# A change to a kernel

A Trainium2 kernel in Tile for eight cores. Each change is traced through the code before it is run; then its result is given, and at the end why.

## The inputs

From the reference program:

~~~python
kernel_name = 'mk_hybrid_d1_jaxref_r8_ea57d9'
~~~

The reference program's inputs, by name, type and shape, before any split over the cores:

~~~text
L0_attn_a_x: bfloat16 [4, 512, 128]
L0_attn_a_log_Lam_real: bfloat16 [64]
L0_attn_a_Lam_imag: bfloat16 [64]
L0_attn_a_B_real: bfloat16 [64, 128]
L0_attn_a_B_imag: bfloat16 [64, 128]
L0_attn_a_C_real: bfloat16 [128, 64]
L0_attn_a_C_imag: bfloat16 [128, 64]
L0_attn_a_D: bfloat16 [128]
L0_attn_a_log_dt: bfloat16 [1]
L0_attn_a_W_out: bfloat16 [128, 128]
L0_attn_a_b_out: bfloat16 [128]
L0_attn_b_Wq: bfloat16 [128, 1024]
L0_attn_b_Wk: bfloat16 [128, 1024]
L0_attn_b_Wv: bfloat16 [128, 1024]
L0_attn_b_Wo: bfloat16 [1024, 128]
L0_attn_b_rel_bias_table: bfloat16 [32, 16]
L0_ffn_router_w: bfloat16 [8, 128]
L0_ffn_w_gate: bfloat16 [8, 128, 256]
L0_ffn_w_up: bfloat16 [8, 128, 256]
L0_ffn_w_down: bfloat16 [8, 256, 128]
~~~

## The kernel

This version passes the check below. Lines that stand in the diff are not repeated here, as marked.

~~~python
import math
from concourse import mybir, bass
from concourse.masks import make_identity
from concourse.libnrt import get_dma_mask_from_physical, logical_to_physical_core_id, PhysicalAddress
F = mybir.dt.float32
B = mybir.dt.bfloat16
A = mybir.AluOpType
AF = mybir.ActivationFunctionType
Pool = mybir.EngineType.Pool
G = [list(range(8))]
MAGIC = 12582912.0
PI = "L0_attn_a_"
PB = "L0_attn_b_"
PF = "L0_ffn_"
def input_shard_spec():
    return {
        PI + "x": (("core_a", "core_b"), None, None),
        PB + "Wq": (None, "hbm"),
        PB + "Wk": (None, "hbm"),
        PB + "Wv": (None, "hbm"),
        PB + "Wo": ("hbm", None),
        PB + "rel_bias_table": (None, "hbm"),
    }
def rev(ap):
    d = [list(x) for x in ap.ap]
    st, n = d[-1]
    d[-1] = [-st, n]
    return bass.AP(tensor=ap.tensor, offset=ap.offset + st * (n - 1), ap=d)
def bucket_ranges():
    def bucket(rel):
        b = 16 if rel > 0 else 0
        rp = abs(rel)
        if rp < 8:
            return b + rp
        v = 8 + int(math.log(rp / 8.0) / math.log(16.0) * 8 + 1e-6)
        return b + min(v, 15)
    out = []
    rel = -255
    while rel <= 255:
        b = bucket(rel)
        e = rel
        while e + 1 <= 255 and bucket(e + 1) == b:
            e += 1
        out.append((rel, e, b))
# ... lines 45 to 53 stand in the diff
        tc.tile_pool(name="psS", bufs=2, space=bass.MemoryType.PSUM) as psS,
        tc.tile_pool(name="psO", bufs=2, space=bass.MemoryType.PSUM) as psO,
        tc.tile_pool(name="psM", bufs=2, space=bass.MemoryType.PSUM) as psM,
        tc.tile_pool(name="dr", bufs=1, space=bass.MemoryType.DRAM) as dr,
        nc.allow_non_contiguous_dma(reason="small parameter loads"),
    ):
        T = lambda shape, dt, name: sb.tile(shape, dt, name=name)
# ... lines 61 to 71 stand in the diff
        bc = T([128, 128], B, "bc")
        cc_ = T([128, 128], B, "cc_")
        wo_ = T([128, 128], B, "wo_")
# ... lines 75 to 105 stand in the diff
        wo = T([128, 4, 128], B, "wo")
        nc.sync.dma_start(out=wq[:], in_=w(PB + "Wq")[:, :])
        nc.sync.dma_start(out=wk[:], in_=w(PB + "Wk")[:, :])
        nc.sync.dma_start(out=wv[:], in_=w(PB + "Wv")[:, :])
        nc.sync.dma_start(out=wo[:], in_=w(PB + "Wo")[:, :].rearrange("(c p) d -> p c d", p=128))
        ident = T([128, 128], B, "ident")
# ... lines 112 to 418 stand in the diff
                    ti = (2 + i) if r & 1 else (1 - i)
                    send(arm, 0, fin[:, r // 2, ti, :], y[:, i, :], 2)
                if r == 0:
                    cc.wait_inc(cc.sems[2], 192, acquire=[fin[:]])
        of = outs[0][:, :, :].rearrange("b (t p) d -> p b t d", p=128)
        nc.sync.dma_start(out=of[0:64], in_=fin[0:64])
        nc.scalar.dma_start(out=of[64:128], in_=fin[64:128])
~~~

## The check

Each version is built for the chip and then run in the instruction-level simulator with its race detector on. The run must end, and the outputs must be finite and agree with the reference within bounds. A version can fail by a data race, a semaphore race, a deadlock, NaN or inf, wrong values, a read of memory that it has not written, or a refusal by the build. The simulator fills memory that was never written with NaN and refuses most reads of bytes that still belong to an earlier tile. Tile gives a tile its slot at its first write; tiles of one tag take their slots in the order in which the code first writes them, while other ready work may be reordered; a deadlock over slots is found when the kernel is built.

## Change 1, to the kernel above

~~~diff
--- before.py
+++ after.py
@@ -45,9 +45,13 @@
         rel = e + 1
     return out
 def kernel(tc, ins, outs):
+    with tc.manual_schedule():
+        emit(tc, ins, outs)
+def emit(tc, ins, outs):
     nc = tc.nc
     V, S, PE, GP = nc.vector, nc.scalar, nc.tensor, nc.gpsimd
     w = lambda k: ins[k]
+    TWO_PI = 2 * math.pi
     with (
         tc.tile_pool(name="sb", bufs=1) as sb,
         tc.tile_pool(name="rot", bufs=2) as rot,
@@ -61,11 +65,7 @@
         bigps = lambda shape, dt=F: psS.tile(shape, dt, name="big", tag="big")
         ops = lambda shape, dt=F: psO.tile(shape, dt, name="o", tag="o")
         mps = lambda shape, dt=F: psM.tile(shape, dt, name="m", tag="m")
-        pid = nc.partition_id()
-        half = pid & 1
-        off = [half + 1, half * 3]
         xs = T([128, 4, 128], B, "xs")
-        nc.sync.dma_start(out=xs[:], in_=w(PI + "x")[0].rearrange("(t p) d -> p t d", p=128))
         lamr = T([128, 1], B, "lamr")
         lami = T([128, 1], B, "lami")
         ldt = T([128, 1], B, "ldt")
@@ -75,31 +75,30 @@
         dd = T([128, 1], B, "dd")
         bo = T([1, 128], B, "bo")
         rw8 = T([8, 128], B, "rw8")
-        for k in range(2):
-            nc.scalar.dma_start(out=lami[64 * k:64 * k + 64, :], in_=w(PI + "Lam_imag")[:].unsqueeze(1))
-            nc.gpsimd.dma_start(out=lamr[64 * k:64 * k + 64, :], in_=w(PI + "log_Lam_real")[:].unsqueeze(1))
+        tabT = T([16, 32], B, "tabT")
+        ctab = T([16, 1], B, "ctab")
+        nc.sync.dma_start(out=xs[:], in_=w(PI + "x")[0].rearrange("(t p) d -> p t d", p=128))
         nc.scalar.dma_start(out=ldt[:], in_=w(PI + "log_dt")[:].unsqueeze(0).to_broadcast([128, 1]))
+        def dup(name):
+            a = w(PI + name)[:]
+            return bass.AP(tensor=a.tensor, offset=a.offset, ap=[[0, 2], [1, 64], [1, 1]])
+        nc.scalar.dma_start(out=lami[:], in_=dup("Lam_imag"))
+        S.preload_act_table(AF.Ln)
+        nc.gpsimd.dma_start(out=lamr[:], in_=dup("log_Lam_real"))
         nc.sync.dma_start(out=bc[0:64, :], in_=w(PI + "B_real")[:, :])
         nc.sync.dma_start(out=bc[64:128, :], in_=w(PI + "B_imag")[:, :])
+        nc.sync.dma_start(out=wo_[:], in_=w(PI + "W_out")[:, :])
         nc.sync.dma_start(out=cc_[:, 0:64], in_=w(PI + "C_real")[:, :])
         nc.sync.dma_start(out=cc_[:, 64:128], in_=w(PI + "C_imag")[:, :])
-        nc.sync.dma_start(out=wo_[:], in_=w(PI + "W_out")[:, :])
-        nc.scalar.dma_start(out=dd[:], in_=w(PI + "D")[:].unsqueeze(1))
-        nc.scalar.dma_start(out=bo[:], in_=w(PI + "b_out")[:].unsqueeze(0))
+        nc.sync.dma_start(out=dd[:], in_=w(PI + "D")[:].unsqueeze(1))
+        nc.sync.dma_start(out=bo[:], in_=w(PI + "b_out")[:].unsqueeze(0))
         nc.sync.dma_start(out=rw8[:], in_=w(PF + "router_w")[:, :])
-        tabT = T([16, 32], B, "tabT")
-        ctab = T([16, 1], B, "ctab")
-        tb = w(PB + "rel_bias_table")
-        for v in range(2):
-            nc.gpsimd.dma_start(out=tabT[8 * v:8 * v + 8, :], in_=tb[:, :].rearrange("b h -> h b"))
-            r = half * 16 + 15 if v == 0 else half * (-16) + 31
-            nc.gpsimd.dma_start(out=ctab[8 * v:8 * v + 8, :], in_=tb[bass.ds(r, 1), :].rearrange("b h -> h b"))
         wg = T([128, 8, 256], B, "wg")
         wu = T([128, 8, 256], B, "wu")
         wd = T([128, 8, 2, 128], B, "wd")
-        nc.scalar.dma_start(out=wg[:], in_=w(PF + "w_gate")[:, :, :].rearrange("e d h -> d e h"))
-        nc.scalar.dma_start(out=wu[:], in_=w(PF + "w_up")[:, :, :].rearrange("e d h -> d e h"))
-        nc.scalar.dma_start(out=wd[:], in_=w(PF + "w_down")[:, :, :].rearrange("e (p t) d -> p e t d", t=2))
+        nc.sync.dma_start(out=wg[:], in_=w(PF + "w_gate")[:, :, :].rearrange("e d h -> d e h"))
+        nc.sync.dma_start(out=wu[:], in_=w(PF + "w_up")[:, :, :].rearrange("e d h -> d e h"))
+        nc.sync.dma_start(out=wd[:], in_=w(PF + "w_down")[:, :, :].rearrange("e (p t) d -> p e t d", t=2))
         wq = T([128, 512], B, "wq")
         wk = T([128, 512], B, "wk")
         wv = T([128, 512], B, "wv")
@@ -112,307 +111,437 @@
         make_identity(nc, ident[:])
         it = T([128, 512], F, "it")
         GP.iota(it[:], [[1, 512]], base=0, channel_multiplier=0, allow_small_or_imprecise_dtypes=True)
-        econ = T([128, 1], F, "econ")
-        V.memset(econ[:], math.e)
+        tb = w(PB + "rel_bias_table")[:, :]
+        for v in range(2):
+            nc.gpsimd.dma_start(out=tabT[8 * v:8 * v + 8, :], in_=tb.rearrange("b h -> h b"))
+        nc.gpsimd.dma_start(out=ctab[:], in_=bass.AP(tensor=tb.tensor, offset=tb.offset + 15 * 8, ap=[[128, 2], [1, 8], [1, 1]]))
+        pid = nc.partition_id()
+        half = pid & 1
+        off = [half + 1, half * 3]
+        sgn = half * 2 - 1
+        fin = T([128, 4, 4, 128], B, "fin")
+        V.memset(fin[:], 0.0)
+        ones1 = T([1, 128], B, "ones1")
+        V.memset(ones1[:], 1.0)
         nhalf = T([128, 4], F, "nhalf")
         V.memset(nhalf[:], -0.5)
-        sel = T([8, 8, 128], B, "sel")
-        GP.memset(sel[:], 1.0)
-        GP.affine_select(out=sel[:], in_=sel[:], pattern=[[1, 8], [0, 128]], compare_op=A.is_equal, fill=0.0, base=0, channel_multiplier=-1)
-        ones1 = T([1, 128], B, "ones1")
-        V.memset(ones1[:], 1.0)
-        S.preload_act_table(AF.Silu)
-        def ln_scale(src, n, nm):
-            st = T([128, n, 6], F, "st" + nm)
-            mv = T([128, n, 2], F, "mv" + nm)
-            rs = T([128, n], F, "rs" + nm)
-            for t in range(n):
-                V.bn_stats(st[:, t, :], src(t))
-                V.bn_aggr(mv[:, t, :], st[:, t, :])
-            ve = T([128, n], F, "ve" + nm)
-            V.tensor_scalar(ve[:], mv[:, :, 1], 1e-5, None, op0=A.add)
-            GP.tensor_tensor(rs[:], ve[:], nhalf[:, 0:n], op=A.pow)
-            return mv, rs
+        epsc = T([128, 1], F, "epsc")
+        V.memset(epsc[:], 1e-5)
+        hpi = T([128, 1], F, "hpi")
+        V.memset(hpi[:], math.pi / 2)
         dt = T([128, 1], F, "dt")
-        mg = T([128, 1], F, "mg")
+        ndt = T([128, 1], F, "ndt")
+        ea = T([128, 1], F, "ea")
         rho = T([128, 1], F, "rho")
         th = T([128, 1], F, "th")
         kk = T([128, 1], F, "kk")
         ft = T([128, 1], F, "ft")
-        GP.tensor_tensor(dt[:], econ[:], ldt[:], op=A.pow)
-        GP.tensor_tensor(mg[:], econ[:], lamr[:], op=A.pow)
-        V.tensor_scalar(mg[:], mg[:], dt[:], -1.0, op0=A.mult, op1=A.mult)
-        GP.tensor_tensor(rho[:], econ[:], mg[:], op=A.pow)
-        V.tensor_tensor(th[:], lami[:], dt[:], op=A.mult)
-        V.tensor_scalar(kk[:], th[:], 1.0 / (2 * math.pi), MAGIC, op0=A.mult, op1=A.add)
-        V.tensor_scalar(kk[:], kk[:], MAGIC, None, op0=A.subtract)
+        st1 = T([128, 4, 6], F, "st1")
+        mv1 = T([128, 4, 2], F, "mv1")
+        rs1 = T([128, 4], F, "rs1")
+        S.activation(dt[:], ldt[:], AF.Exp)
         c1 = 6.28125
         c2 = 0.0019350051879882812
-        c3 = 2 * math.pi - c1 - c2
-        for c in (c1, c2, c3):
-            V.scalar_tensor_tensor(th[:], kk[:], -c, th[:], op0=A.mult, op1=A.add)
-        V.tensor_scalar(ft[:], th[:], 1.0 / (2 * math.pi), None, op0=A.mult)
-        tabs = []
-        for nm, ph in (("sin", 0.0), ("cos", 0.25)):
-            g = T([128, 512], F, "g" + nm)
-            nr = T([128, 512], F, "n" + nm)
-            tab = T([128, 512], B, "t" + nm)
-            V.tensor_scalar(g[:], it[:], ft[:], ph, op0=A.mult, op1=A.add)
-            V.tensor_scalar(nr[:], g[:], MAGIC, MAGIC, op0=A.add, op1=A.subtract)
-            V.tensor_tensor(g[:], g[:], nr[:], op=A.subtract)
-            S.activation(tab[:], g[:], AF.Sin, scale=2 * math.pi * (1 - 1e-6))
-            tabs.append(tab)
-        sin, cos = tabs
+        c3 = TWO_PI - c1 - c2
+        V.tensor_tensor(th[:], lami[:], dt[:], op=A.mult)
+        V.bn_stats(st1[:, 0, :], xs[:, 0, :])
+        V.tensor_scalar(kk[:], th[:], 1.0 / TWO_PI, MAGIC, op0=A.mult, op1=A.add)
+        V.bn_stats(st1[:, 1, :], xs[:, 1, :])
+        V.tensor_scalar(kk[:], kk[:], MAGIC, None, op0=A.subtract)
+        V.bn_stats(st1[:, 2, :], xs[:, 2, :])
+        V.scalar_tensor_tensor(th[:], kk[:], -c1, th[:], op0=A.mult, op1=A.add)
+        V.bn_stats(st1[:, 3, :], xs[:, 3, :])
+        V.scalar_tensor_tensor(th[:], kk[:], -c2, th[:], op0=A.mult, op1=A.add)
+        V.bn_aggr(mv1[:, 0, :], st1[:, 0, :])
+        V.bn_aggr(mv1[:, 1, :], st1[:, 1, :])
+        V.scalar_tensor_tensor(th[:], kk[:], -c3, th[:], op0=A.mult, op1=A.add)
+        V.bn_aggr(mv1[:, 2, :], st1[:, 2, :])
+        V.bn_aggr(mv1[:, 3, :], st1[:, 3, :])
+        V.tensor_scalar(ft[:], th[:], 1.0 / TWO_PI, None, op0=A.mult)
+        V.tensor_scalar(ndt[:], dt[:], -1.0, None, op0=A.mult)
+        S.activation(ea[:], lamr[:], AF.Exp)
         bT = mps([128, 128], B)
         PE.transpose(bT[:], bc[:], ident[:])
+        S.activation(rs1[:], mv1[:, :, 1], AF.Ln, bias=epsc[:])
+        S.activation(rs1[:], rs1[:], AF.Exp, scale=-0.5)
+        S.activation(rho[:], ea[:], AF.Exp, scale=ndt[:])
+        nct = T([16, 1], F, "nct")
+        GP.tensor_scalar(nct[:], ctab[:], -1.0, None, op0=A.mult)
+        etab = T([16, 32], F, "etab")
+        S.activation(etab[:], tabT[:], AF.Exp, bias=nct[:])
         b1 = T([128, 128], B, "b1")
         b2 = T([128, 128], B, "b2")
-        V.tensor_scalar(b1[:], bT[:], dt[:], None, op0=A.mult)
-        V.tensor_copy(b2[:, 0:64], b1[:, 64:128])
-        V.tensor_scalar(b2[:, 64:128], b1[:, 0:64], -1.0, None, op0=A.mult)
+        S.activation(b1[:], bT[:], AF.Copy, scale=dt[:])
+        S.activation(b2[:, 0:64], bT[:, 64:128], AF.Copy, scale=dt[:])
+        S.activation(b2[:, 64:128], bT[:, 0:64], AF.Copy, scale=ndt[:])
+        S.preload_act_table(AF.Silu)
+        g = T([128, 512], F, "g")
+        nr = T([128, 512], F, "nr")
+        ph = T([128, 512], F, "ph")
+        pa_ = T([128, 512], F, "pa_")
+        sin = T([128, 512], B, "sin")
+        cos = T([128, 512], B, "cos")
+        V.tensor_scalar(g[:], it[:], ft[:], None, op0=A.mult)
+        V.tensor_scalar(nr[:], g[:], MAGIC, MAGIC, op0=A.add, op1=A.subtract)
+        V.tensor_tensor(ph[:], g[:], nr[:], op=A.subtract)
+        S.activation(sin[:], ph[:], AF.Sin, scale=TWO_PI * (1 - 1e-6))
+        xT = T([128, 512], B, "xT")
+        xtp = mps([128, 512], B)
+        xn1 = T([128, 4, 128], B, "xn1")
+        for t in range(4):
+            V.tensor_scalar(xn1[:, t, :], xs[:, t, :], mv1[:, t, 0:1], rs1[:, t:t + 1], op0=A.subtract, op1=A.mult)
+            PE.transpose(xtp[:, 128 * t:128 * t + 128], xn1[:, t, :], ident[:])
+        V.scalar_tensor_tensor(pa_[:], ph[:], -1.0, ph[:], op0=A.mult, op1=A.max)
+        V.tensor_copy(xT[:], xtp[:])
+        S.activation(cos[:], pa_[:], AF.Sin, scale=-TWO_PI * (1 - 1e-6), bias=hpi[:])
+        u = bigps([128, 2, 512])
+        PE.matmul(u[:, 1, :], b2[:], xT[:], start=True, stop=True)
+        PE.matmul(u[:, 0, :], b1[:], xT[:], start=True, stop=True)
+        woT = T([128, 128], B, "woT")
+        m3 = T([128, 128], B, "m3")
+        cA = T([128, 128], B, "cA")
+        cB = T([128, 128], B, "cB")
+        m12 = T([128, 2, 128], B, "m12")
+        rwT = T([128, 8], B, "rwT")
         wT = mps([128, 128], B)
         PE.transpose(wT[:], wo_[:], ident[:])
-        woT = T([128, 128], B, "woT")
         S.copy(woT[:], wT[:])
-        m3 = T([128, 128], B, "m3")
         ddf = T([128, 1], F, "ddf")
         GP.tensor_copy(ddf[:], dd[:])
-        GP.tensor_scalar(m3[:], woT[:], ddf[:], None, op0=A.mult)
-        cA = T([128, 128], B, "cA")
-        cB = T([128, 128], B, "cB")
         GP.tensor_copy(cA[:, 0:64], cc_[:, 0:64])
         GP.tensor_scalar(cA[:, 64:128], cc_[:, 64:128], -1.0, None, op0=A.mult)
-        GP.tensor_copy(cB[:, 0:64], cA[:, 64:128])
+        GP.tensor_scalar(cB[:, 0:64], cc_[:, 64:128], -1.0, None, op0=A.mult)
         GP.tensor_scalar(cB[:, 64:128], cc_[:, 0:64], -1.0, None, op0=A.mult)
-        m1 = T([128, 128], B, "m1")
-        m2 = T([128, 128], B, "m2")
+        S.activation(m3[:], wT[:], AF.Copy, scale=ddf[:])
         mp = mps([128, 2, 128])
         PE.matmul(mp[:, 0, :], cA[:], woT[:], start=True, stop=True)
         PE.matmul(mp[:, 1, :], cB[:], woT[:], start=True, stop=True)
-        S.copy(m1[:], mp[:, 0, :])
-        S.copy(m2[:], mp[:, 1, :])
+        S.copy(m12[:], mp[:])
         rwp = mps([128, 8], B)
         PE.transpose(rwp[:], rw8[:], ident[0:8, 0:8])
-        rwT = T([128, 8], B, "rwT")
         S.copy(rwT[:], rwp[:])
-        mv, rs = ln_scale(lambda t: xs[:, t, :], 4, "1")
-        xT = T([128, 512], B, "xT")
-        xtp = mps([128, 512], B)
-        for t in range(4):
-            xn = rot.tile([128, 128], B, name="xn")
-            V.tensor_scalar(xn[:], xs[:, t, :], mv[:, t, 0:1], rs[:, t:t + 1], op0=A.subtract, op1=A.mult)
-            PE.transpose(xtp[:, 128 * t:128 * t + 128], xn[:], ident[:])
-        V.tensor_copy(xT[:], xtp[:])
-        u = bigps([128, 2, 512])
-        PE.matmul(u[:, 0, :], b1[:], xT[:], start=True, stop=True)
-        PE.matmul(u[:, 1, :], b2[:], xT[:], start=True, stop=True)
-        ua = T([128, 512], F, "ua")
-        ub = T([128, 512], F, "ub")
+        xo = T([128, 2, 128], B, "xo")
+        for i in range(2):
+            GP.tensor_copy(xo[:, i, :], xT[:, bass.ds(off[i] * 128, 128)])
+        ua = T([128, 512], B, "ua")
+        ub = T([128, 512], B, "ub")
         z = T([128, 512], B, "z")
+        V.tensor_tensor(ub[:], u[:, 1, :], sin[:], op=A.mult)
         V.tensor_tensor(ua[:], u[:, 0, :], cos[:], op=A.mult)
-        V.tensor_tensor(ub[:], u[:, 1, :], sin[:], op=A.mult)
         V.tensor_tensor(ua[:], ua[:], ub[:], op=A.add)
         V.tensor_tensor_scan(z[:], rho[:, 0:1].to_broadcast([128, 512]), ua[:], 0.0, op0=A.mult, op1=A.add)
         x1 = T([128, 2, 128], F, "x1")
+        oo = [ops([128, 128]) for _ in range(2)]
+        zz = T([128, 2, 2, 128], B, "zz")
+        for i in range(2):
+            PE.matmul(oo[i][:], xo[:, i, :], m3[:], start=True, stop=False)
+            PE.matmul(oo[i][:], ones1[:], bo[:], start=False, stop=False)
         for i in range(2):
             sl = bass.ds(off[i] * 128, 128)
-            zc = rot.tile([128, 128], B, name="zc")
-            zs = rot.tile([128, 128], B, name="zs")
-            xo = rot.tile([128, 128], B, name="xo")
-            V.tensor_tensor(zc[:], cos[:, sl], z[:, sl], op=A.mult)
-            V.tensor_tensor(zs[:], sin[:, sl], z[:, sl], op=A.mult)
-            V.tensor_copy(xo[:], xT[:, sl])
-            o = ops([128, 128])
-            PE.matmul(o[:], zc[:], m1[:], start=True, stop=False)
-            PE.matmul(o[:], zs[:], m2[:], start=False, stop=False)
-            PE.matmul(o[:], xo[:], m3[:], start=False, stop=False)
-            PE.matmul(o[:], ones1[:], bo[:], start=False, stop=True)
-            V.tensor_tensor(x1[:, i, :].unsqueeze(1), o[:].unsqueeze(1), xs[:, bass.ds(off[i], 1), :], op=A.add)
-        def moe(xin, out, nm, out_dt):
-            mv, rs = ln_scale(lambda t: xin[:, t, :], 2, "m" + nm)
-            hi = T([128, 2, 128], B, "hi" + nm)
-            lo = T([128, 2, 128], B, "lo" + nm)
+            V.tensor_tensor(zz[:, i, 0, :], cos[:, sl], z[:, sl], op=A.mult)
+            V.tensor_tensor(zz[:, i, 1, :], sin[:, sl], z[:, sl], op=A.mult)
+            PE.matmul(oo[i][:], zz[:, i, 0, :], m12[:, 0, :], start=False, stop=False)
+            PE.matmul(oo[i][:], zz[:, i, 1, :], m12[:, 1, :], start=False, stop=True)
+        for i in range(2):
+            V.tensor_tensor(x1[:, i, :].unsqueeze(1), oo[i][:].unsqueeze(1), xs[:, bass.ds(off[i], 1), :], op=A.add)
+        sel = T([8, 8, 128], B, "sel")
+        GP.memset(sel[:], 1.0)
+        GP.affine_select(out=sel[:], in_=sel[:], pattern=[[1, 8], [0, 128]], compare_op=A.is_equal, fill=0.0, base=0, channel_multiplier=-1)
+        ebs = T([16, 3, 256], B, "ebs")
+        eb = T([16, 512], B, "eb")
+        tt = T([128, 2, 8, 3, 128], B, "tt")
+        ebd = dr.tile([2, 24, 256], B, name="ebd")
+        def rel_tables():
+            GP.memset(ebs[:], 0.0)
+            for lo_, hi_, b in bucket_ranges():
+                GP.tensor_copy(eb[:, 255 - hi_:255 - lo_ + 1], etab[:, b:b + 1].to_broadcast([16, hi_ - lo_ + 1]))
+            for ei, e in enumerate((-1, 0, 1)):
+                GP.tensor_copy(ebs[:, ei, 0:255], eb[:, bass.ds(sgn * (128 * e) + 128, 255)])
+            nc.sync.dma_start(out=ebd[:].rearrange("v (h e) r -> (v h) (e r)", e=3), in_=ebs[:].rearrange("p e r -> p (e r)"))
+            for p in range(2):
+                v = half if p == 0 else 1 - half
+                src = ebd[bass.ds(v, 1)]
+                ap = bass.AP(tensor=src.tensor, offset=src.offset, ap=[[1, 128], [256, 24], [1, 128]])
+                nc.sync.dma_start(out=tt[:, p].rearrange("k h e j -> k (h e) j"), in_=ap)
+        def ln_stats(xin, nm):
+            st = T([128, 2, 6], F, "st" + nm)
+            mv = T([128, 2, 2], F, "mv" + nm)
+            ve = T([128, 2], F, "ve" + nm)
+            rs = T([128, 2], F, "rs" + nm)
+            xc = T([128, 2, 128], F, "xc" + nm)
+            for i in range(2):
+                V.bn_stats(st[:, i, :], xin[:, i, :])
+            for i in range(2):
+                V.bn_aggr(mv[:, i, :], st[:, i, :])
+            V.tensor_scalar(ve[:], mv[:, :, 1], 1e-5, None, op0=A.add)
+            GP.tensor_tensor(rs[:], ve[:], nhalf[:, 0:2], op=A.pow)
+            for i in range(2):
+                V.tensor_scalar(xc[:, i, :], xin[:, i, :], mv[:, i, 0:1], None, op0=A.subtract)
+            return xc, rs
+        def moe(xin, out, nm, after_stats=None, before_b=None):
+            S.preload_act_table(AF.Silu)
+            xc, rs = ln_stats(xin, "m" + nm)
+            if after_stats:
+                after_stats()
+            hl = T([128, 2, 2, 128], B, "hl" + nm)
             tp = mps([128, 2, 2, 128], B)
             hT = T([128, 2, 2, 128], B, "hT" + nm)
             for i in range(2):
-                xf = rot.tile([128, 128], F, name="xf")
-                V.tensor_scalar(xf[:], xin[:, i, :], mv[:, i, 0:1], rs[:, i:i + 1], op0=A.subtract, op1=A.mult)
-                V.tensor_copy(hi[:, i, :], xf[:])
-                V.tensor_tensor(lo[:, i, :], xf[:], hi[:, i, :], op=A.subtract)
-                PE.transpose(tp[:, 0, i, :], hi[:, i, :], ident[:])
-                PE.transpose(tp[:, 1, i, :], lo[:, i, :], ident[:])
-            V.tensor_copy(hT[:], tp[:])
+                V.tensor_scalar(hl[:, 0, i, :], xc[:, i, :], rs[:, i:i + 1], None, op0=A.mult)
+            for i in range(2):
+                V.scalar_tensor_tensor(hl[:, 1, i, :], xc[:, i, :], rs[:, i:i + 1], hl[:, 0, i, :], op0=A.mult, op1=A.subtract)
+            for k in range(2):
+                for i in range(2):
+                    PE.transpose(tp[:, k, i, :], hl[:, k, i, :], ident[:])
+                S.copy(hT[:, k], tp[:, k])
+            xT_ = hT[:, 0].rearrange("p i t -> p (i t)")
+            G_, U_ = [None] * 4, [None] * 4
+            slu = T([128, 4, 2, 2, 256], B, "slu" + nm)
+            h = T([128, 4, 2, 2, 256], B, "h" + nm)
+            usb = T([128, 4, 2, 256], B, "usb" + nm)
+            xg = T([128, 8, 256], B, "xg" + nm)
+            def gate(j):
+                G_[j] = bigps([128, 2, 2, 256])
+                for e in range(2):
+                    for t in range(2):
+                        PE.matmul(G_[j][:, e, t, :], wg[:, 2 * j + e, t::2], xT_, start=True, stop=True)
+            def up(j):
+                U_[j] = bigps([128, 2, 2, 256])
+                for e in (1, 0):
+                    for t in range(2):
+                        PE.matmul(U_[j][:, e, t, :], wu[:, 2 * j + e, t::2], xg[:, 2 * j + e, :], start=True, stop=True)
+            acc = [ops([128, 128]) for _ in range(2)]
+            def down(j):
+                for e in range(2):
+                    for i in range(2):
+                        for t in range(2):
+                            PE.matmul(acc[i][:], h[:, j, e, t, 128 * i:128 * i + 128], wd[:, 2 * j + e, t, :],
+                                      start=(j == 0 and e == 0 and t == 0), stop=(j == 3 and e == 1 and t == 1))
+            gate(0)
             lg = mps([128, 2, 8])
             for i in range(2):
-                PE.matmul(lg[:, i, :], hT[:, 0, i, :], rwT[:], start=True, stop=False)
-                PE.matmul(lg[:, i, :], hT[:, 1, i, :], rwT[:], start=False, stop=True)
+                for k in range(2):
+                    PE.matmul(lg[:, i, :], hT[:, k, i, :], rwT[:], start=(k == 0), stop=(k == 1))
+            gate(1)
             sg = T([128, 2, 8], F, "sg" + nm)
             m8 = T([128, 2, 8], F, "m8" + nm)
             sm = T([128, 2, 8], F, "sm" + nm)
             sr = T([128, 2], F, "sr" + nm)
             ge = T([128, 2, 8], B, "ge" + nm)
             S.activation(sg[:], lg[:], AF.Tanh, scale=0.5)
-            V.tensor_scalar(sg[:], sg[:], 0.5, 0.5, op0=A.mult, op1=A.add)
+            for j in range(2):
+                S.activation(slu[:, j], G_[j][:], AF.Silu)
             for i in range(2):
                 V.max(m8[:, i, :], lg[:, i, :])
+            V.tensor_scalar(sg[:], sg[:], 1.0, None, op0=A.add)
+            for i in range(2):
                 V.scalar_tensor_tensor(sm[:, i, :], lg[:, i, :], m8[:, i, 1:2], sg[:, i, :], op0=A.is_ge, op1=A.mult, accum_out=sr[:, i:i + 1])
-            V.tensor_scalar(sr[:], sr[:], 1e-10, None, op0=A.add)
+            V.tensor_scalar(sr[:], sr[:], 2e-10, None, op0=A.add)
             V.reciprocal(sr[:], sr[:])
+            for i in range(2):
+                V.tensor_scalar(ge[:, i, :], sm[:, i, :], sr[:, i:i + 1], None, op0=A.mult)
+            gate(2)
+            S.activation(slu[:, 2], G_[2][:], AF.Silu)
             gp = mps([8, 2, 128], B)
             for i in range(2):
-                V.tensor_scalar(ge[:, i, :], sm[:, i, :], sr[:, i:i + 1], None, op0=A.mult)
                 PE.transpose(gp[:, i, :], ge[:, i, :], ident[:])
             geT = T([8, 256], B, "geT" + nm)
             V.tensor_copy(geT[:], gp[:].rearrange("e i t -> e (i t)"))
-            xg = T([128, 8, 256], B, "xg" + nm)
-            for q in range(2):
-                gb = bigps([128, 4, 256])
-                for e in range(4):
-                    PE.matmul(gb[:, e, :], sel[:, 4 * q + e, :], geT[:], start=True, stop=True)
-                V.tensor_tensor(xg[:, 4 * q:4 * q + 4, :], gb[:], hT[:, 0].rearrange("p i t -> p (i t)").unsqueeze(1).to_broadcast([128, 4, 256]), op=A.mult)
-            acc = [ops([128, 128]) for _ in range(2)]
-            xT_ = hT[:, 0].rearrange("p i t -> p (i t)")
-            for e in range(8):
-                gu = bigps([128, 2, 2, 256])
-                for t in range(2):
-                    PE.matmul(gu[:, 0, t, :], wg[:, e, t::2], xT_, start=True, stop=True)
-                for t in range(2):
-                    PE.matmul(gu[:, 1, t, :], wu[:, e, t::2], xg[:, e, :], start=True, stop=True)
-                sl_ = rot.tile([128, 2, 256], B, name="sl_")
-                h = rot.tile([128, 2, 256], B, name="h")
-                S.activation(sl_[:], gu[:, 0], AF.Silu)
-                V.tensor_tensor(h[:], gu[:, 1], sl_[:], op=A.mult)
-                for i in range(2):
-                    for t in range(2):
-                        PE.matmul(acc[i][:], h[:, t, 128 * i:128 * i + 128], wd[:, e, t, :], start=(e == 0 and t == 0), stop=(e == 7 and t == 1))
+            gate(3)
+            S.activation(slu[:, 3], G_[3][:], AF.Silu)
+            def chunk(j):
+                gb = mps([128, 2, 256])
+                for e in range(2):
+                    PE.matmul(gb[:, e, :], sel[:, 2 * j + e, :], geT[:], start=True, stop=True)
+                V.tensor_tensor(xg[:, 2 * j:2 * j + 2, :], gb[:], xT_.unsqueeze(1).to_broadcast([128, 2, 256]), op=A.mult)
+            def glue(j):
+                S.copy(usb[:, j], U_[j][:, 1])
+                eng = GP if j in (0, 1) else V
+                if eng is GP:
+                    GP.tensor_tensor(h[:, j, 1], usb[:, j], slu[:, j, 1], op=A.mult)
+                V.tensor_tensor(h[:, j, 0], U_[j][:, 0], slu[:, j, 0], op=A.mult)
+                if eng is V:
+                    V.tensor_tensor(h[:, j, 1], usb[:, j], slu[:, j, 1], op=A.mult)
+            chunk(0)
+            chunk(1)
+            up(0)
+            chunk(2)
+            glue(0)
+            up(1)
+            chunk(3)
+            glue(1)
+            up(2)
+            down(0)
+            glue(2)
+            up(3)
+            down(1)
+            glue(3)
+            down(2)
+            down(3)
             for i in range(2):
                 V.tensor_tensor(out[:, i, :], xin[:, i, :], acc[i][:], op=A.add)
-        ctf = T([16, 1], F, "ctf")
-        GP.tensor_copy(ctf[:], ctab[:])
-        tdf = T([16, 32], F, "tdf")
-        GP.tensor_scalar(tdf[:], tabT[:], ctf[:], None, op0=A.subtract)
-        etab = T([16, 32], F, "etab")
-        GP.tensor_tensor(etab[:], econ[0:16, 0:1].to_broadcast([16, 32]), tdf[:], op=A.pow)
-        eb = T([16, 512], B, "eb")
-        for lo_, hi_, b in bucket_ranges():
-            GP.tensor_copy(eb[:, 255 - hi_:255 - lo_ + 1], etab[:, b:b + 1].to_broadcast([16, hi_ - lo_ + 1]))
-        ebs = T([16, 3, 256], B, "ebs")
-        GP.memset(ebs[:], 0.0)
-        sgn = half * 2 - 1
-        for ei, e in enumerate((-1, 0, 1)):
-            V.tensor_copy(ebs[:, ei, 0:255], eb[:, bass.ds(sgn * (128 * e) + 128, 255)])
-        ebd = dr.tile([2, 24, 256], B, name="ebd")
-        nc.gpsimd.dma_start(out=ebd[:].rearrange("v (h e) r -> (v h) (e r)", e=3), in_=ebs[:].rearrange("p e r -> p (e r)"))
-        tt = T([128, 2, 8, 3, 128], B, "tt")
-        for p in range(2):
-            src = ebd[p]
-            ap = bass.AP(tensor=src.tensor, offset=src.offset, ap=[[1, 128], [256, 24], [1, 128]])
-            nc.sync.dma_start(out=tt[:, p].rearrange("k h e j -> k (h e) j"), in_=ap)
-        xr = T([128, 2, 128], B, "xr")
+        xsend = T([128, 2, 2, 128], B, "xsend")
+        xr = T([128, 2, 2, 128], B, "xr")
         prem = T([128, 2, 128], B, "prem")
-        fin = T([128, 4, 4, 128], B, "fin")
-        GP.memset(fin[:], 0.0)
+        vv = T([128, 4, 8, 65], B, "vv")
         with tc.collective(replica_groups=G, shared_outs=[xr[:], prem[:], fin[:]], sems=3) as cc:
             def send(arm, dst_rank, o_, i_, sem):
                 r = arm.logical % 8
-                ph = logical_to_physical_core_id(arm.logical - r + dst_rank, arm.node_id_4)
-                pa = PhysicalAddress.from_phys(ph)
+                ph_ = logical_to_physical_core_id(arm.logical - r + dst_rank, arm.node_id_4)
+                pa = PhysicalAddress.from_phys(ph_)
                 cc.remote_dma(o_, i_, remote_sem=cc.sems[sem], pid=pa.pnc, routing_id=pa.rid,
-                              dma_engine_mask=get_dma_mask_from_physical(int(arm) % 128, ph))
+                              dma_engine_mask=get_dma_mask_from_physical(int(arm) % 128, ph_))
+            def bg():
+                rel_tables()
+                GP.memset(vv[:, :, :, 64:65], 1.0)
             x2 = T([128, 2, 128], F, "x2")
-            moe(x1, x2, "a", F)
-            mv, rs = ln_scale(lambda t: x2[:, t, :], 2, "3")
-            xa = T([128, 2, 128], B, "xa")
+            moe(x1, x2, "a", after_stats=bg)
+            S.preload_act_table(AF.Exp)
+            xc, rs = ln_stats(x2, "3")
+            xn3 = T([128, 2, 128], B, "xn3")
             tp = mps([128, 2, 128], B)
             for i in range(2):
-                xn = rot.tile([128, 128], B, name="xn")
-                V.tensor_scalar(xn[:], x2[:, i, :], mv[:, i, 0:1], rs[:, i:i + 1], op0=A.subtract, op1=A.mult)
-                PE.transpose(tp[:, i, :], xn[:], ident[:])
-            V.tensor_copy(xa[:], tp[:])
+                V.tensor_scalar(xn3[:, i, :], xc[:, i, :], rs[:, i:i + 1], None, op0=A.mult)
+                PE.transpose(tp[:, i, :], xn3[:, i, :], ident[:])
+            S.copy(xsend[:, :, 0, :], tp[:])
+            V.tensor_copy(xsend[:, :, 1, :], rev(tp[:]))
             for arm in tc.SwitchCoreId([Pool], n=256):
                 for i in range(2):
-                    send(arm, (arm.logical % 8) ^ 1, xr[:, 1 - i, :], xa[:, i, :], 0)
+                    send(arm, (arm.logical % 8) ^ 1, xr[:, 1 - i], xsend[:, i], 0)
             cc.wait_inc(cc.sems[0], 32, acquire=[xr[:]])
-            src = [xr[:].rearrange("p i t -> p (i t)"), xa[:].rearrange("p i t -> p (i t)")]
-            xrv = T([128, 2, 128], B, "xrv")
-            xav = T([128, 2, 128], B, "xav")
-            V.tensor_copy(xav[:], rev(xa[:]))
-            V.tensor_copy(xrv[:], rev(xr[:]))
-            srv = [xrv, xav]
+            src = [xr, xsend]
             qT = T([128, 4, 512], B, "qT")
             kT = T([128, 4, 512], B, "kT")
-            vv = T([128, 4, 8, 65], B, "vv")
-            GP.memset(vv[:, :, :, 64:65], 1.0)
-            for s in (1, 0):
-                for wt, dst in ((wq, qT), (wk, kT)):
-                    pp = bigps([128, 4, 256])
-                    for c in range(4):
-                        PE.matmul(pp[:, c, :], wt[:, 128 * c:128 * c + 128], src[s] if wt is wq else srv[s][:].rearrange("p i t -> p (i t)"), start=True, stop=True)
-                    if wt is wq:
-                        V.tensor_copy(dst[:, :, 256 * s:256 * s + 256], pp[:])
-                    else:
-                        S.copy(dst[:, :, 256 * s:256 * s + 256], pp[:])
-                pp = bigps([128, 2, 512])
+            def proj_qk(wt, dst, s, which, cp, alloc):
+                for c2 in range(2):
+                    pp = alloc([128, 2, 256])
+                    for c in range(2):
+                        PE.matmul(pp[:, c, :], wt[:, 256 * c2 + 128 * c:256 * c2 + 128 * c + 128], src[s][:, :, which, :], start=True, stop=True)
+                    cp(dst[:, 2 * c2:2 * c2 + 2, 256 * s:256 * s + 256], pp[:])
+            def proj_v(s):
                 for i in range(2):
-                    PE.matmul(pp[:, i, :], srv[s][:, i, :], wv[:], start=True, stop=True)
-                V.tensor_copy(vv[:, 2 * s:2 * s + 2, :, 0:64], pp[:].rearrange("p i (h d) -> p i h d", d=64))
+                    pp = mps([128, 512])
+                    PE.matmul(pp[:], src[s][:, i, 1, :], wv[:], start=True, stop=True)
+                    V.tensor_copy(vv[:, 2 * s + i, :, 0:64], pp[:].rearrange("p (h d) -> p h d", d=64))
+            proj_qk(wq, qT, 1, 0, S.copy, mps)
+            proj_qk(wk, kT, 1, 1, V.tensor_copy, ops)
+            P = [[T([128, 2, 4, 256], B, "P%d%d" % (p, hp)) for hp in range(4)] for p in range(2)]
+            sp_ = {}
+            def scores(p, g_, hp):
+                sp = bigps([128, 2, 2, 256])
+                for k_ in range(2):
+                    ks = 2 * g_ + k_
+                    for a in range(2):
+                        PE.matmul(sp[:, a, k_, :], kT[64 * a:64 * a + 64, hp, 128 * ks:128 * ks + 128],
+                                  qT[64 * a:64 * a + 64, hp, 256 * p:256 * p + 256], start=True, stop=True)
+                S.activation(P[p][hp][:, :, 2 * g_:2 * g_ + 2, :], sp[:], AF.Exp)
+            def bias(p, g_, hp, eng):
+                for k_ in range(2):
+                    ks = 2 * g_ + k_
+                    qs = [q for q in (2 * p, 2 * p + 1) if abs(q - ks) <= 1]
+                    if not qs:
+                        continue
+                    n = len(qs) * 128
+                    c0 = (qs[0] - 2 * p) * 128
+                    e0 = (qs[0] - ks + 1) * 128
+                    tv = tt[:, p, 2 * hp:2 * hp + 2].rearrange("p h e j -> p h (e j)")[:, :, e0:e0 + n]
+                    pv = P[p][hp][:, :, ks, c0:c0 + n]
+                    eng.tensor_tensor(pv, pv, tv, op=A.mult)
+            oo = {}
+            ot = [T([128, 4, 256], B, "ot%d" % p) for p in range(2)]
+            def pv(p, hp):
+                if hp % 2 == 0:
+                    oo[p] = [ops([128, 4, 65]) for _ in range(2)]
+                for a in range(2):
+                    for qt in range(2):
+                        for ks in range(4):
+                            PE.matmul(oo[p][qt][:, 2 * (hp % 2) + a, :], P[p][hp][:, a, ks, 128 * qt:128 * qt + 128],
+                                      vv[:, ks, 2 * hp + a, :], start=(ks == 0), stop=(ks == 3))
+            on_ = {}
+            def norm(p, hg):
+                for qt in range(2):
+                    rc = rot.tile([128, 4], F, name="rc")
+                    on_[p, hg, qt] = on = T([128, 4, 64], B, "on%d%d%d" % (p, hg, qt))
+                    V.reciprocal(rc[:], oo[p][qt][:, :, 64])
+                    V.tensor_tensor(on[:], oo[p][qt][:, :, 0:64], rc[:].unsqueeze(2).to_broadcast([128, 4, 64]), op=A.mult)
+            def otr(p, hg):
+                tp = mps([128, 2, 2, 128], B)
+                for qt in range(2):
+                    for c in range(2):
+                        PE.transpose(tp[:, c, qt, :], on_[p, hg, qt][:].rearrange("p h d -> p (h d)")[:, 128 * c:128 * c + 128], ident[:])
+                V.tensor_copy(ot[p][:, 2 * hg:2 * hg + 2, :], tp[:].rearrange("p c q t -> p c (q t)"))
             part = T([128, 2, 128], B, "part")
             pown = T([128, 2, 128], F, "pown")
-            for p in range(2):
-                ot = T([128, 4, 256], B, "ot%d" % p)
-                for hg in range(2):
-                    oo = [ops([128, 4, 65]) for _ in range(2)]
-                    for hh in range(2):
-                        hp = 2 * hg + hh
-                        P = rot.tile([128, 2, 4, 256], B, name="P")
-                        for g in range(2):
-                            sp = bigps([128, 2, 2, 256])
-                            for kk_ in range(2):
-                                ks = 2 * g + kk_
-                                for a in range(2):
-                                    PE.matmul(sp[:, a, kk_, :], kT[64 * a:64 * a + 64, hp, 128 * ks:128 * ks + 128],
-                                              qT[64 * a:64 * a + 64, hp, 256 * p:256 * p + 256], start=True, stop=True)
-                            S.activation(P[:, :, 2 * g:2 * g + 2, :], sp[:], AF.Exp)
-                            for kk_ in range(2):
-                                ks = 2 * g + kk_
-                                qs = [q for q in (2 * p, 2 * p + 1) if abs(q - ks) <= 1]
-                                if not qs:
-                                    continue
-                                n = len(qs) * 128
-                                c0 = (qs[0] - 2 * p) * 128
-                                e0 = (qs[0] - ks + 1) * 128
-                                tv = tt[:, p, 2 * hp:2 * hp + 2].rearrange("p h e j -> p h (e j)")[:, :, e0:e0 + n]
-                                V.tensor_tensor(P[:, :, ks, c0:c0 + n], P[:, :, ks, c0:c0 + n], tv, op=A.mult)
-                        for a in range(2):
-                            for qt in range(2):
-                                for ks in range(4):
-                                    PE.matmul(oo[qt][:, 2 * hh + a, :], P[:, a, ks, 128 * qt:128 * qt + 128], vv[:, ks, 2 * hp + a, :], start=(ks == 0), stop=(ks == 3))
-                    for qt in range(2):
-                        rc = rot.tile([128, 4], F, name="rc")
-                        on = rot.tile([128, 4, 64], B, name="on")
-                        V.reciprocal(rc[:], oo[qt][:, :, 64])
-                        V.tensor_tensor(on[:], oo[qt][:, :, 0:64], rc[:].unsqueeze(2).to_broadcast([128, 4, 64]), op=A.mult)
-                        tp = mps([128, 2, 128], B)
-                        for c in range(2):
-                            PE.transpose(tp[:, c, :], on[:].rearrange("p h d -> p (h d)")[:, 128 * c:128 * c + 128], ident[:])
-                        V.tensor_copy(ot[:, 2 * hg:2 * hg + 2, 128 * qt:128 * qt + 128], tp[:])
+            def wproj(p):
+                fo = mps([128, 2, 128])
                 for i in range(2):
-                    fo = mps([128, 128])
                     for c in range(4):
-                        PE.matmul(fo[:], ot[:, c, 128 * i:128 * i + 128], wo[:, c, :], start=(c == 0), stop=(c == 3))
-                    if p == 0:
-                        V.tensor_copy(part[:, i, :], fo[:])
-                    else:
-                        V.tensor_tensor(pown[:, i, :], fo[:], x2[:, i, :], op=A.add)
+                        PE.matmul(fo[:, i, :], ot[p][:, c, 128 * i:128 * i + 128], wo[:, c, :], start=(c == 0), stop=(c == 3))
                 if p == 0:
-                    for arm in tc.SwitchCoreId([Pool], n=256):
-                        for i in range(2):
-                            send(arm, (arm.logical % 8) ^ 1, prem[:, 1 - i, :], part[:, i, :], 1)
+                    V.tensor_copy(part[:], fo[:])
+                else:
+                    V.tensor_tensor(pown[:], fo[:], x2[:], op=A.add)
+            scores(1, 1, 0)
+            scores(1, 1, 1)
+            proj_v(1)
+            proj_qk(wq, qT, 0, 0, V.tensor_copy, mps)
+            scores(1, 1, 2)
+            for hp in range(3):
+                bias(1, 1, hp, GP)
+            proj_qk(wk, kT, 0, 1, V.tensor_copy, mps)
+            scores(1, 1, 3)
+            bias(1, 1, 3, GP)
+            scores(0, 1, 0)
+            proj_v(0)
+            scores(0, 1, 1)
+            bias(0, 1, 0, V)
+            scores(0, 1, 2)
+            bias(0, 1, 1, V)
+            scores(0, 1, 3)
+            bias(0, 1, 2, V)
+            scores(0, 0, 0)
+            bias(0, 1, 3, V)
+            scores(0, 0, 1)
+            bias(0, 0, 0, V)
+            scores(0, 0, 2)
+            pv(0, 0)
+            bias(0, 0, 1, V)
+            scores(0, 0, 3)
+            pv(0, 1)
+            bias(0, 0, 2, V)
+            norm(0, 0)
+            scores(1, 0, 0)
+            pv(0, 2)
+            otr(0, 0)
+            bias(0, 0, 3, V)
+            scores(1, 0, 1)
+            pv(0, 3)
+            bias(1, 0, 0, V)
+            norm(0, 1)
+            scores(1, 0, 2)
+            pv(1, 0)
+            otr(0, 1)
+            wproj(0)
+            for arm in tc.SwitchCoreId([Pool], n=256):
+                for i in range(2):
+                    send(arm, (arm.logical % 8) ^ 1, prem[:, 1 - i, :], part[:, i, :], 1)
+            bias(1, 0, 1, V)
+            scores(1, 0, 3)
+            pv(1, 1)
+            bias(1, 0, 2, V)
+            norm(1, 0)
+            pv(1, 2)
+            otr(1, 0)
+            bias(1, 0, 3, V)
+            pv(1, 3)
+            norm(1, 1)
+            otr(1, 1)
+            wproj(1)
             cc.wait_inc(cc.sems[1], 32, acquire=[prem[:]])
             x3 = T([128, 2, 128], F, "x3")
             V.tensor_tensor(x3[:], pown[:], prem[:], op=A.add)
             y = T([128, 2, 128], B, "y")
-            moe(x3, y, "b", B)
+            moe(x3, y, "b")
             for arm in tc.SwitchCoreId([Pool], n=256):
                 r = arm.logical % 8
                 for i in range(2):
~~~

### Trace

1. The hunks in order.
 - `kernel` now calls `emit` under `tc.manual_schedule()`.
 - The partition-id expressions move down.
 - `lami` and `lamr` are loaded with `dup`, and loads move between queues.
 - `tabT` and `ctab` load later, `ctab` through a hand-built AP. `fin` is cleared on V.
 - `dt`, `rho`, `rs1` and `etab` now use S Exp/Ln. `cos` comes from `pa_`.
 - `m12` replaces `m1` and `m2`; `ua` and `ub` become bf16.
 - `rel_tables` runs inside the first `moe` and selects its DRAM row by `v`.
 - `moe` is pipelined over pairs of experts.
 - `xsend`/`xr` become [128,2,2,128].
 - Attention is split into helpers in a written order, with `P` in eight tiles.

2. Can the written order block on a "big" slot? One tile is 4 KiB, two banks, two slots. `u` takes 0, G0 takes 1, and G1 takes 0 after `u`'s two V reads. G2 needs G0: `S.activation(slu[:, j], G_[j][:], AF.Silu)` for j=0,1 precedes `gate(2)`. G3 needs G1, read there too. U0 needs G2 and U1 needs G3, both read above. U2 needs U0: `glue(0)` stands before `up(1)`. U3 needs U1: `glue(1)` precedes `up(2)`. Each `scores` call reads its own tile at once. No slot waits on later code.

3. Tag "o", two banks. The S4 pair is read by the `x1` additions before `acc`. `acc` is first written in `down(0)` and read at the end of `moe`, then `proj_qk(..., ops)` uses two tiles and copies each. `pv(0, 0)` opens a pair; `pv(0, 2)` needs it free, and `norm(0, 0)` is earlier. `pv(1, 0)` follows `norm(0, 1)`, `pv(1, 2)` follows `norm(1, 0)`, and the second `acc` follows `norm(1, 1)`. It closes.

4. Tag "m", two banks. The order is bT, xtp, wT, mp, rwp, tp, lg, gp, four `gb`, and so on. wT takes bT's slot after `b1` and `b2` are read; rwp takes wT's after `woT` and `m3`, both written before it. gp takes tp's after the `hT` copies. `gb` 0 takes lg's after the `scalar_tensor_tensor` pair. Later `proj`, `otr` and `wproj` tiles are evacuated in the same call. Eight banks in all: 4+2+2.

5. Are accumulation groups broken by a neighbour's start? By the Trainium skill's PSUM page, a first matmul clears bits over the whole bank × quadrants. `oo[0]` and `oo[1]` interleave, but each has its own bank. `acc[0]` and `acc[1]` likewise; the first touch of each is e=0,t=0 with start. In `lg` and `fo`, group i=0 ends before i=1 starts. In `pv` the four `ks` of one column group are consecutive. In `scores`, row tile a writes bank a, so two row tiles never meet in a bank. It closes.

6. Same-bank engine pairs: `tp` is read by `S.copy(xsend[:, :, 0, :], tp[:])` and V's reversed copy, `lg` by S and V. Tile serialises a same-bank pair within a tensor. `U_[j][:, 1]` on S and `U_[j][:, 0]` on V are different banks.

7. Is every `P` block written before `pv`? `pv(0, 0)` needs scores and biases (0,1,0) and (0,0,0): all precede. `pv(0, 2)` needs `bias(0, 0, 2, V)`, two calls earlier. `pv(0, 3)` follows `bias(0, 0, 3, V)`. `pv(1, 1)` follows `bias(1, 0, 1, V)`; `pv(1, 3)` follows `bias(1, 0, 3, V)`. kT and qT for s=1 exist before `scores(1, 1, 0)`, for q of s=0 before `scores(0, 1, 0)`, for k of s=0 likewise. `vv` has both halves and the ones column from `bg` before `pv(0, 0)`. `bias(0, 1, hp)` touches ks=2 only, as |1-3|=2.

8. Do the relative tables keep their values? Before: half=0 gives v0 row 15, v1 row 31; half=1 swaps them, and p reads `ebd[p]`. Now `ctab` starts at 15*8 with step 128 = 16 rows of 8, so v0 is row 15, v1 row 31. `v = half if p == 0 else 1 - half` gives p0 row 31 for half=1 and row 15 for half=0. They agree. The windows start at 0, 128 or 256 and end at most at 511; `eb` columns 0..510 are written. `tt` reaches r = 254 at most. The GP dynamic slices read SBUF only. `offset=src.offset` must carry the register term; if it did not, values would be wrong. How the builder holds that term is not printed.

9. Shapes: `ctab[:]` is [16,1] and its source is [2,8,1]; `lami[:]` is [128,1] against [2,64,1]. Element counts 16 and 128 agree, in row order. `src[s][:, :, which, :]` is [128,2,128] against an output of [128,256], both 256 columns. No printed line shows that rank must match, but this is a residual build risk. The source with step 0 is a broadcast, which the DMA page permits.

10. Arithmetic. rho = exp(-dt·exp(lamr)), as before. rs1 = exp(-0.5·ln(var+1e-5)). `b2` has bT columns 64..127 times dt and 0..63 times -dt, as before. cos: π/2 − 2π|ph| lies in [−π/2, π/2], and equals cos(2πph). `sg` is doubled and its epsilon is 2e-10, so the ratio stays. `ua`/`ub` in bf16 add rounding of about 0.4%, the level `z` had already; a router near-tie could flip, but nothing makes it likely.

11. Legality: GP operands are all SBUF: `usb`, `slu`, `P`, `tt`, `xT`, `ctab`, `cc_`. S reads bT, wT and mp in PSUM. V takes one PSUM tensor per instruction. Copy with a [128,1] scale is a scale operand of ACTIVATE. All two-input V operations start in partition 0.

12. Collective. Two sends of 16 give 32 on sems[0] and two give 32 on sems[1]; the waits are 32 each. Each core sends before it waits, so no ring forms. `xr[:, 1 - i]` and `xsend[:, i]` are both [128,2,128]. `xr` is first read in `proj_qk(wq, qT, 0, ...)`, after the acquire. `xsend` and `part` are never rewritten. `fin` is cleared before the collective is entered. The sems[2] part is unchanged.

13. Space: the large tiles are slu, h, usb and xg twice (48 KiB), P 32 KiB, tt 12 KiB, weights about 16 KiB, phase tables about 14 KiB; the rest brings about 165 KiB of roughly 208 KiB. Names differ between the two `moe` calls through `nm`.

14. Weighing: no slot cycle, no unwritten read, no unmatched count was found. The riskiest new access is the `tt` load through `ebd[bass.ds(v, 1)]`, whose row choice closes by `v = half if p == 0 else 1 - half` provided the offset carries the register. The remaining doubt is a builder refusal over ranks or `1 - half`. The forecast is a pass.

Verdict before the run: it passes the check (chance of passing: 70 in 100).

### Result

The version passed the check.

## Why change 1 passed

A near version read memory that it had not written, or went out of bounds:

~~~text
concourse.bass_interp.WorkerFailure: Worker process crashed during simulation: 1 (exit code 1), 2 (exit code 1)
Worker 1 raised RuntimeError: Attempt to read data for sbuf tensor P13_1079 (id: 108) accessed memory that's uninitialized
(The other workers' errors are in this exception's `raised`, and on stderr.)
~~~

From that version to this one:

~~~diff
--- before.py
+++ after.py
@@ -120,4 +120,6 @@
         off = [half + 1, half * 3]
         sgn = half * 2 - 1
+        fin = T([128, 4, 4, 128], B, "fin")
+        V.memset(fin[:], 0.0)
         ones1 = T([1, 128], B, "ones1")
         V.memset(ones1[:], 1.0)
@@ -382,5 +384,4 @@
         xr = T([128, 2, 2, 128], B, "xr")
         prem = T([128, 2, 128], B, "prem")
-        fin = T([128, 4, 4, 128], B, "fin")
         vv = T([128, 4, 8, 65], B, "vv")
         with tc.collective(replica_groups=G, shared_outs=[xr[:], prem[:], fin[:]], sems=3) as cc:
@@ -394,5 +395,4 @@
                 rel_tables()
                 GP.memset(vv[:, :, :, 64:65], 1.0)
-                GP.memset(fin[:], 0.0)
             x2 = T([128, 2, 128], F, "x2")
             moe(x1, x2, "a", after_stats=bg)
@@ -487,8 +487,9 @@
             proj_qk(wq, qT, 0, 0, V.tensor_copy, mps)
             scores(1, 1, 2)
-            for hp in range(4):
+            for hp in range(3):
                 bias(1, 1, hp, GP)
             proj_qk(wk, kT, 0, 1, V.tensor_copy, mps)
             scores(1, 1, 3)
+            bias(1, 1, 3, GP)
             scores(0, 1, 0)
             proj_v(0)
~~~

The near version broke in the hand-written order of attention. `bias` multiplies in place, `eng.tensor_tensor(pv, pv, tv, op=A.mult)`, so its block must already be written by `scores`, whose `S.activation(P[p][hp][:, :, 2 * g_:2 * g_ + 2, :], sp[:], AF.Exp)` is the first write of those columns.

In the near version `for hp in range(4):` issued `bias(1, 1, 3, GP)` before `scores(1, 1, 3)`. No earlier line writes columns ks=2 and 3 of `P[1][3]`, and for p=1, g_=1 both ks have both q tiles in range, so those columns were read. The message names `P13_1079` as uninitialized, which matches the name built by `"P%d%d" % (p, hp)`. It does not name the instruction, but in the printed order every other read of that tile follows the writes of its columns, which leaves this bias as the reader. Here the loop is `range(3)`, and `bias(1, 1, 3, GP)` follows `scores(1, 1, 3)`.

The other calls hold too: every `bias(p, g_, hp, ...)` comes after its own `scores(p, g_, hp)` and before `pv(p, hp)`. The rule comes from the code and from the message. Had the near order run on with garbage, the later Exp would overwrite the product, so the bias would be lost (not run).

On a chip. No chip run of this version is shown, and a pass in the simulator leaves that open.

The trace in hindsight. Step 7 comes closest: it checks for some of the `pv` calls that scores or biases precede, but it does not test the order of `bias` after `scores` for the (1, 1, hp) blocks, which is where the near version failed. Step 14 instead ranked the `tt` load as the riskiest access. The right outcome thus rests on an incomplete check.

One count is false. Step 7 says `bias(0, 0, 2, V)` is "two calls earlier" than `pv(0, 2)`. It is three calls earlier, with `norm(0, 0)` and `scores(1, 0, 0)` between.

The pass settles, for this build and simulator run, the doubts of steps 8, 9 and 14: the register-held offset of `ebd[bass.ds(v, 1)]`, the differing ranks, and `1 - half`. Step 13 is an estimate, and its total is too low: the printed tiles add up to about 177 KiB, not 165, which is still under 208 KiB; the pass shows that the tiles fit.

To carry over. When a pipelined order is written out by hand, check for each in-place update that its block's first writer comes earlier in the code, as well as that the update precedes its final reader.
